# A change to a kernel

A Trainium2 kernel in Tile. Each change is traced through the code before it is run; then its result is given, and at the end why.

## The inputs

From the reference program:

~~~python
kernel_name = 'mk_conv_preact_d2_conv_nchw512_2547f3'
~~~

The reference program's inputs, by name, type and shape:

~~~text
x: float32 [4, 512, 64, 64]
L0_conv_norm_g: float32 [512]
L0_conv_norm_b: float32 [512]
L0_conv_in_proj_w: float32 [512, 128]
L0_conv_conv_w: float32 [256, 4]
L0_conv_conv_b: float32 [256]
L0_conv_x_proj_w: float32 [40, 256]
L0_conv_dt_proj_w: float32 [256, 8]
L0_conv_dt_proj_b: float32 [256]
L0_conv_A_log: float32 [256, 16]
L0_conv_D_param: float32 [256]
L0_conv_out_proj_w: float32 [128, 256]
L0_conv_proj_w: float32 [512, 512]
L0_conv_proj_b: float32 [512]
L0_conv_skip_scale: float32 [1]
L1_conv_w_qkv: float32 [1536, 512]
L1_conv_b_qkv: float32 [1536]
L1_conv_w_out: float32 [512, 512]
L1_conv_b_out: float32 [512]
~~~

## The kernel

This version passes the check below. Lines that stand in the diff are not repeated here, as marked.

~~~python
from contextlib import ExitStack
import concourse.bass as bass
import concourse.tile as tile
from concourse import mybir
from concourse.masks import make_identity
from concourse._compat import with_exitstack
F32 = mybir.dt.float32
BF16 = mybir.dt.bfloat16
AF = mybir.ActivationFunctionType
ALU = mybir.AluOpType
AX = mybir.AxisListType
P = 128
T = 512
NST = 16
NTAP = 4
RANK = 8
GROUP = 16
HEAD = 64
@with_exitstack
def kernel_body(
    ctx: ExitStack,
    tc: tile.TileContext,
    x: bass.AP,
    norm_g: bass.AP,
    norm_b: bass.AP,
    in_w: bass.AP,
    conv_w: bass.AP,
    conv_b: bass.AP,
    xp_w: bass.AP,
    dt_w: bass.AP,
    dt_b: bass.AP,
    a_log: bass.AP,
    d_par: bass.AP,
    op_w: bass.AP,
    proj_w: bass.AP,
    proj_b: bass.AP,
    skip: bass.AP,
    wqk: bass.AP,
    wv: bass.AP,
    b_qkv: bass.AP,
    w_out: bass.AP,
    b_out: bass.AP,
    out: bass.AP,
):
    nc = tc.nc
    B, C, L = x.shape
    NC = C // P
    NT = L // T
    DI = conv_b.shape[0]
    NH = DI // P
    SUB = T // P
    LANE = 32
    CUT = T - T // 4
    BLK = 32
    KS = P // BLK
    NQ = NST // KS
    NJ = P // BLK
    const = ctx.enter_context(tc.tile_pool(name="const", bufs=1))
    small = ctx.enter_context(tc.tile_pool(name="small", bufs=2))
    wk = ctx.enter_context(tc.tile_pool(name="wk", bufs=2))
    LEAD = 2
    dram = ctx.enter_context(tc.tile_pool(name="dram", bufs=2, space=bass.MemoryType.DRAM))
    ps_y = ctx.enter_context(tc.tile_pool(name="ps_y", bufs=1, space=bass.MemoryType.PSUM))
# ... lines 64 to 75 stand in the diff
        xt = wk.tile([P, NC, T], F32, tag="x", name=name, bufs=3)
        nc.sync.dma_start(xt, src)
        return xt
    def load_x(b, t, why):
# ... lines 80 to 87 stand in the diff
        out=grp, in_=grp, compare_op=ALU.is_ge, fill=0.0, base=0,
        pattern=[[-GROUP, P // GROUP], [0, GROUP]], channel_multiplier=1,
    )
    nc.gpsimd.affine_select(
        out=grp, in_=grp, compare_op=ALU.is_ge, fill=0.0, base=GROUP - 1,
        pattern=[[GROUP, P // GROUP], [0, GROUP]], channel_multiplier=-1,
    )
    grp = grp.rearrange("p g i -> p (g i)")
    sel = const.tile([P, NQ, KS, BLK], BF16, tag="sel", name="sel")
    nc.vector.memset(sel, 0.0)
    for i in range(1, 4):
        r = slice(i * LANE, (i + 1) * LANE)
        nc.vector.tensor_copy(
            sel[r].rearrange("p q k i -> p (q k) i"),
            ident[r, i * LANE : i * LANE + NST].unsqueeze(2).to_broadcast([LANE, NST, BLK]),
        )
    sel = sel.rearrange("p q k i -> p q (k i)")
    minus = const.tile([P, P], BF16, tag="minus", name="minus")
    nc.vector.memset(minus, 0.0)
    nc.vector.tensor_scalar(minus[2 * LANE :, :], ident[2 * LANE :, :], -1.0, None, ALU.mult)
    fold = const.tile([P, BLK], F32, tag="fold", name="fold")
    for k in range(KS):
        r = slice(k * BLK, (k + 1) * BLK)
        nc.vector.tensor_copy(fold[r, :], ident[r, r])
    eps = const.tile([P, 1], F32, tag="eps", name="eps")
    nc.vector.memset(eps, 1e-5)
    mhalf = const.tile([P, NC], F32, tag="mhalf", name="mhalf")
    nc.vector.memset(mhalf, -0.5)
    def column(v, n, name):
        t = const.tile([P, n], F32, tag=name, name=name)
        nc.scalar.dma_start(t, v.rearrange("(c p) -> p c", p=P))
        return t
    def rows(v, t, queue=nc.scalar):
        queue.dma_start(t, v.rearrange("(c p) f -> p c f", p=P))
        return t
    def const_rows(v, name):
        return rows(v, const.tile([P, v.shape[0] // P, v.shape[1]], F32, tag=name, name=name))
    w_cv = const.tile([P, NTAP, DI], F32, tag="w_cv", name="w_cv")
    w_x = wk.tile([P, DI], F32, tag="bx", name="w_x", bufs=3)
    nc.scalar.dma_start(w_x, in_w[:, 0:DI])
    conv_bc = wk.tile([P, NTAP, DI], F32, tag="h", name="conv_bc", bufs=2)
    nc.scalar.dma_start(conv_bc, conv_w.partition_broadcast(P))
    nc.vector.tensor_tensor(w_cv, conv_bc, w_x.unsqueeze(1).to_broadcast([P, NTAP, DI]), ALU.mult)
    w_z = const.tile([P, DI], F32, tag="w_z", name="w_z")
    nc.scalar.dma_start(w_z, in_w[:, DI : 2 * DI])
    cb = column(conv_b, NH, "cb")
    w_xp = const.tile([P, NH, P], F32, tag="w_xp", name="w_xp")
    nc.vector.memset(w_xp, 0.0)
    for i in range(1, 4):
        nc.scalar.dma_start(
            w_xp[:, :, i * LANE : i * LANE + NST],
            xp_w[:, RANK + NST : RANK + 2 * NST].rearrange("(c p) f -> p c f", p=P),
        )
    nc.scalar.dma_start(
# ... lines 142 to 149 stand in the diff
    for e in range(NH):
        nc.vector.tensor_scalar(dg[:, e, :], ident, dpar[:, e : e + 1], None, ALU.mult)
    g_sb = column(norm_g, NC, "g_sb")
    b_sb = column(norm_b, NC, "b_sb")
    a_sb = rows(a_log, wk.tile([P, NH, NST], F32, tag="sq", name="a_sb", bufs=4))
    w_op = const_rows(op_w, "w_op")
    sk = const.tile([P, 1], F32, tag="sk", name="sk")
    nc.scalar.dma_start(sk, skip.partition_broadcast(P))
    w_pr = const_rows(proj_w, "w_pr")
    pb = column(proj_b, NC, "pb")
    w_qk = const_rows(wqk, "w_qk")
    bqk = const.tile([P, 2 * C], BF16, tag="bqk", name="bqk")
    b_all = wk.tile([P, 2 * C], F32, tag="bx", name="b_all", bufs=3)
    nc.scalar.dma_start(b_all, b_qkv[0 : 2 * C].partition_broadcast(P))
    bv = column(b_qkv[2 * C : 3 * C], NC, "bv")
    bo = column(b_out, NC, "bo")
    nc.vector.tensor_copy(bqk, b_all)
    for i in (2, 3):
        r = slice(i * LANE, P)
        nc.vector.tensor_tensor(b_all[r, :], b_all[r, :], bqk[r, :], ALU.subtract)
        nc.vector.tensor_copy(bqk[r, :], b_all[r, :])
    a_k = wk.tile([P, NH, KS, NQ], F32, tag="sq", name="a_k", bufs=4)
    nc.scalar.activation(a_k, a_sb.rearrange("p e (q k) -> p e k q", k=KS), AF.Exp)
    nc.vector.tensor_scalar(a_k, a_k, -1.0, None, ALU.mult)
    a_t = const.tile([P, NH, NJ, NQ], F32, tag="a_t", name="a_t")
    for k in range(KS):
        for j in range(NJ):
            nc.sync.dma_start(
                a_t[k * BLK : (k + 1) * BLK, :, j, :], a_k[j * BLK : (j + 1) * BLK, :, k, :]
            )
    for o in range(NC):
        pw = work_bank(f"pw_{o}")
        for c in range(NC):
            mm(
                pw[:, 0:1], w_pr[:, c, o * P : (o + 1) * P], b_sb[:, c : c + 1],
                start=(c == 0), stop=(c == NC - 1),
            )
        nc.vector.tensor_tensor(pb[:, o : o + 1], pb[:, o : o + 1], pw[:, 0:1], ALU.add)
    for c in range(NC):
        nc.vector.tensor_scalar(w_pr[:, c, :], w_pr[:, c, :], g_sb[:, c : c + 1], None, ALU.mult)
    def stats_tile(name):
        return small.tile([P, NC, NT, 6], F32, tag="stats", name=name)
    def stats_end(stats, name):
        mv = small.tile([P, NC, 2], F32, tag="mv", name=f"mv_{name}")
        for c in range(NC):
            nc.vector.bn_aggr(mv[:, c, :], stats[:, c, :, :].rearrange("p t s -> p (t s)"))
        cm = small.tile([P, NC], F32, tag="cm", name=f"cm_{name}")
        nc.vector.tensor_copy(cm, mv[:, :, 0])
        pm = work_bank(f"pm_{name}")
        mm(pm[:, 0:NC], grp, cm, start=True, stop=True)
        gm = small.tile([P, NC], F32, tag="gm", name=f"gm_{name}")
        nc.vector.tensor_copy(gm, pm[:, 0:NC])
        dev = small.tile([P, NC], F32, tag="dev", name=f"dev_{name}")
        nc.vector.tensor_tensor(dev, cm, gm, ALU.subtract)
        nc.vector.tensor_tensor(dev, dev, dev, ALU.mult)
        nc.vector.tensor_tensor(dev, dev, mv[:, :, 1], ALU.add)
        pv = work_bank(f"pv_{name}")
# ... lines 207 to 212 stand in the diff
        nc.vector.tensor_scalar(ngm, gm, -1.0, None, ALU.mult)
        nc.vector.tensor_tensor(off, ngm, gr, ALU.mult)
        return gr, off, ngm
    def group_norm(dst, xt, norm):
        gr, off, _ = norm
        for c in range(NC):
            nc.scalar.activation(
# ... lines 220 to 253 stand in the diff
                nc.scalar.activation(
                    v[:, c, :], v[:, c, :], AF.Identity,
# ... lines 256 to 266 stand in the diff
            nc.gpsimd.tensor_copy(xn[:, :, 0 : NTAP - 1], prev_pad)
        yield from group_norm(body, body, norm)
        yield from layer_norm(body, f"a_{b}_{t}", True)
        nc.gpsimd.tensor_copy(pad, xn[:, :, T : T + NTAP - 1])
    def projected(ym, stats, x1, b, t):
# ... lines 272 to 327 stand in the diff
        d_rows = dram.tile([P, NH, T], F32, tag=f"d_rows{v}", name=f"d_rows{v}_{nm}")
        nc.sync.dma_start(d_rows, f["both"][:, v])
        f["d_rows", v] = d_rows
    def spread(f, e, nm):
        d = wk.tile([P, 2, NJ, T], F32, tag="d_all", name=f"d_all_{nm}_{e}")
        for v in range(2):
            src = f["d_rows", v].rearrange("(j i) e t -> i e j t", i=BLK)[:, e]
            for k in range(KS):
                nc.sync.dma_start(d[k * BLK : (k + 1) * BLK, v], src)
        f["d_all", e] = d
    def mixers(f, nm):
        pd = work_bank(f"pd_{nm}")
        for e in range(NH):
# ... lines 341 to 357 stand in the diff
    BEHIND = [s + 1 for s in AWAY]
    def place(g):
        n, r = divmod(g, SLOTS)
# ... lines 361 to 384 stand in the diff
        dAs[k] = ps_d.tile([P, T], F32, tag="dA", name=f"dA_{k}")
        nc.scalar.activation(
            dAs[k], fs[n]["d_all", e][:, 0, j, :], AF.Exp, scale=a_t[:, e, j, q : q + 1]
        )
    def drive(g):
        n, e, q, jj = place(g)
        bxs[g] = wk.tile([P, 2, T], F32, tag="bx", name=f"bx_{g}", bufs=3)
        nc.gpsimd.tensor_tensor(
            bxs[g], fs[n]["d_all", e][:, 1, jj * 2 : jj * 2 + 2, :], bc(b_all[g // JJ], 2), ALU.mult
        )
    def slot(g, last, after):
        n, e, q, jj = place(g)
        b, t, c = steps[n]
        if g + 2 < last:
            drive(g + 2)
# ... lines 400 to 405 stand in the diff
            j = jj * 2 + i
            nc.vector.tensor_tensor_scan(
                h[:, j, :], dAs.pop(2 * g + i), bxs[g][:, i, :],
                0.0 if t == 0 else st[:, c, e, q, j : j + 1], ALU.mult, ALU.add,
            )
            if 2 * g + i + LEAD < 2 * last:
                decay(2 * g + i + LEAD)
            if i == 0 and g and (g - 1) % SLOTS not in BEHIND:
                product(g - 1, last)
        del bxs[g]
        if jj == JJ - 1:
            nc.gpsimd.tensor_copy(st[:, c, e, q, :], h[:, :, T - 1])
            nc.gpsimd.tensor_tensor(
                h[:, :, CUT:], h[:, :, CUT:], bc(c_sb.pop(g // JJ), NJ), ALU.mult
            )
        if g % SLOTS in BEHIND:
            product(g, last)
        after()
    def product(g, last):
# ... lines 425 to 432 stand in the diff
            fold_states(g)
    def fold_states(g):
        n, e, q, _ = place(g)
        if q == 0:
            ys[n, e] = ps_y.tile([P, T], F32, tag="y", name=f"y_{n}_{e}")
            mm(ys[n, e], dg[:, e, :], fs[n]["xz"][:, 0, e, :], start=True, stop=False)
        h = hs.pop(g // JJ)
# ... lines 440 to 453 stand in the diff
            mm(f["po"], w_op[:, e, :], f["xz"][:, 1, e, :], start=(e == 0), stop=(e == NH - 1))
# ... lines 455 to 460 stand in the diff
            yield
            for c in range(NC):
                nc.vector.bn_stats(stats[:, c, t, :], xt[:, c, :])
                if c % 2:
# ... lines 465 to 485 stand in the diff
                        start=True, stop=False,
                    )
                    for c in range(NC):
                        mm(
# ... lines 490 to 549 stand in the diff
                    pm[:, 0:1], m2[:, p, o * P : (o + 1) * P], bv[:, p : p + 1],
                    start=(p == 0), stop=False,
                )
            for m in range(NC):
                mm(
# ... lines 555 to 581 stand in the diff
    fs = [{} for _ in steps]
    xn, pads = {}, {}
    norms, stats1, x1s = {}, {}, {}
    st = const.tile([P, NC, NH, NQ, NJ], F32, tag="st", name="st")
    def run(pieces):
        for _ in pieces:
            pass
    def input_norm(b):
        stats = stats_tile(f"st0_{b}")
        yield from stats0(stats, b)
        norms[b] = stats_end(stats, f"a{b}")
        yield
    def tile_norm(b, t):
        xn[b, t] = wk.tile([P, NC, NTAP - 1 + T], F32, tag="xn", name=f"xn_{b}_{t}", bufs=3)
        pads[b, t] = small.tile([P, NC, NTAP - 1], F32, tag="pad", name=f"pad_{b}_{t}")
        yield from normed(
            xn[b, t], pads[b, t], pads[b, t - 1] if t else None, b, t, norms[b]
        )
    def leave(b, t):
        if t == 0:
            stats1[b] = stats_tile(f"st1_{b}")
            x1s[b] = [
                dram.tile([P, NC, T], F32, tag="x1", name=f"x1_{b}_{i}", bufs=3 * NT)
                for i in range(NT)
            ]
        ym = xn[b, t][:, :, NTAP - 1 : NTAP - 1 + T]
        yield from projected(ym, stats1[b], x1s[b][t], b, t)
        if t == NT - 1:
            yield
            norms[b, 1] = stats_end(stats1[b], f"b{b}")
            add_to(rest, attention(b, x1s[b], norms[b, 1]))
            yield
    def step_inputs(n):
        b, t, c = steps[n]
# ... lines 616 to 631 stand in the diff
    run(tile_norm(0, 0))
    for n in range(2):
        run(step_inputs(n))
        silu(n)
    run(mixers(fs[0], names[0]))
    time_banks(fs[0], names[0])
    time_steps(fs[0], names[0])
    for v in range(2):
        to_rows(fs[0], v, names[0])
    spread(fs[0], 0, names[0])
    run(mixers(fs[1], names[1]))
# ... lines 643 to 655 stand in the diff
            nxt = fs[n + 1] if n + 1 < N else None
# ... lines 657 to 725 stand in the diff
    with_skip(fs[N - 1], xn[B - 1, NT - 1], NC - 1)
    add_to(late, leave(B - 1, NT - 1))
    while late or rest:
        one(late) or one(rest)
def kernel(**inputs):
    import numpy as _np
    import concourse.bacc as _bacc
    import concourse.tile as _tile
    from concourse import mybir as _mybir
    from concourse.bass_utils import run_bass_kernel_spmd as _run
    a = {k: _np.asarray(v) for k, v in inputs.items()}
    x = a["x"]
    n_b, n_c, hh, ww = x.shape
    l0 = {k[8:]: v for k, v in a.items() if k.startswith("L0_conv_")}
    l1 = {k[8:]: v for k, v in a.items() if k.startswith("L1_conv_")}
    heads = n_c // HEAD
    laid = {
        "x": x.reshape(n_b, n_c, hh * ww),
        "norm_g": l0["norm_g"],
        "norm_b": l0["norm_b"],
        "in_w": l0["in_proj_w"].T,
        "conv_w": l0["conv_w"].T,
        "conv_b": l0["conv_b"],
        "xp_w": l0["x_proj_w"].T,
        "dt_w": l0["dt_proj_w"].T,
        "dt_b": l0["dt_proj_b"],
        "a_log": l0["A_log"],
        "d_par": l0["D_param"],
        "op_w": l0["out_proj_w"].T,
        "proj_w": l0["proj_w"].T,
        "proj_b": l0["proj_b"],
        "skip": l0["skip_scale"],
        "wqk": l1["w_qkv"][: 2 * n_c].T,
        "wv": l1["w_qkv"][2 * n_c :],
        "b_qkv": l1["b_qkv"],
        "w_out": l1["w_out"].reshape(n_c, HEAD, heads).transpose(2, 1, 0).reshape(n_c, n_c),
        "b_out": l1["b_out"],
    }
    nc = _bacc.Bacc("TRN2", target_bir_lowering=False, num_devices=1)
    arrays, args = {}, []
    for name, v in laid.items():
        v = _np.ascontiguousarray(v)
        arrays[f"in_{name}_dram"] = v
        args.append(
            nc.dram_tensor(f"in_{name}_dram", v.shape, _mybir.dt.from_np(v.dtype), kind="ExternalInput").ap()
        )
    args.append(
        nc.dram_tensor("out_0_dram", (n_b, n_c, hh * ww), _mybir.dt.from_np(_np.dtype("float32")), kind="ExternalOutput").ap()
    )
    with _tile.TileContext(nc) as tc:
        kernel_body(tc, *args)
    r = _run(nc, [arrays], core_ids=[0])
    return r.results[0]["out_0_dram"].reshape(n_b, n_c, hh, ww)
~~~

## The check

Each version is built for the chip and then run in the instruction-level simulator with its race detector on. The run must end, and the outputs must be finite and agree with the reference within bounds. A version can fail by a data race, a semaphore race, a deadlock, NaN or inf, wrong values, a read of memory that it has not written, or a refusal by the build. The simulator fills memory that was never written with NaN and refuses most reads of bytes that still belong to an earlier tile. Tile gives a tile its slot at its first write; tiles of one tag take their slots in the order in which the code first writes them, while other ready work may be reordered; a deadlock over slots is found when the kernel is built.

## Change 1, to the kernel above

~~~diff
--- before.py
+++ after.py
@@ -64,12 +64,36 @@
     ps_c = ctx.enter_context(tc.tile_pool(name="ps_c", bufs=1, space=bass.MemoryType.PSUM))
     ps_d = ctx.enter_context(tc.tile_pool(name="ps_d", bufs=LEAD, space=bass.MemoryType.PSUM))
     ps_w = ctx.enter_context(tc.tile_pool(name="ps_w", bufs=4, space=bass.MemoryType.PSUM))
+    BANKS = 4
+    held, now, due = [0], [None], []
     def work_bank(name):
+        held[0] += 1
         return ps_w.tile([P, T], F32, tag="w", name=name)
+    def free(n=1):
+        held[0] -= n
+    def later(n, what):
+        done = []
+        def both():
+            what()
+            done.append(True)
+        if now[0] is None:
+            both()
+        else:
+            due.append((now[0] + n, both))
+        return done
+    def until(*done):
+        while not all(done):
+            yield "wait"
+    def pause(n):
+        return until(later(n, lambda: None))
+    def room():
+        while now[0] is not None and held[0] >= limit[0]:
+            yield "wait"
+    limit, norming = [BANKS], []
     def cols(v, b):
         return v[b].rearrange("(c p) l -> p c l", p=P)
-    def mm(out_, lhsT, rhs, **how):
-        work["mm"] += (0.25 if rhs.dtype == BF16 else 1.0) * rhs.shape[-1] / T
+    def mm(out_, lhsT, rhs, abreast=1, **how):
+        work["mm"] += (0.25 if rhs.dtype == BF16 else 1.0) * rhs.shape[-1] / T / abreast
         nc.tensor.matmul(out_, lhsT, rhs, **how)
     work = {"mm": 0.0}
     def load(src, name):
@@ -80,8 +104,12 @@
         return load(cols(x, b)[:, :, t * T : (t + 1) * T], f"x{why}_{b}_{t}")
     ident = const.tile([P, P], F32, tag="ident", name="ident")
     make_identity(nc, ident)
-    ones_c = const.tile([P, P], F32, tag="ones_c", name="ones_c")
-    nc.vector.memset(ones_c, 1.0 / C)
+    ones = const.tile([P, LANE], F32, tag="ones", name="ones")
+    nc.vector.memset(ones, 1.0)
+    mean = const.tile([P, 1], F32, tag="mean", name="mean")
+    nc.vector.memset(mean, 0.0)
+    for i in range(NC):
+        nc.vector.memset(mean[i * LANE : i * LANE + 1, :], 1.0 / C)
     grp = const.tile([P, P // GROUP, GROUP], F32, tag="grp", name="grp")
     nc.gpsimd.memset(grp, 1.0 / GROUP)
     nc.gpsimd.affine_select(
@@ -142,8 +170,14 @@
         w_xp[:, :, 0 : RANK + NST],
         xp_w[:, 0 : RANK + NST].rearrange("(c p) f -> p c f", p=P),
     )
-    w_dt = const.tile([RANK, DI], F32, tag="w_dt", name="w_dt")
-    nc.scalar.dma_start(w_dt, dt_w)
+    nc.scalar.dma_start(
+        w_xp[:, :, LANE + NST : LANE + NST + RANK], xp_w[:, 0:RANK].rearrange("(c p) f -> p c f", p=P)
+    )
+    w_dt = const.tile([NH * LANE, P], F32, tag="w_dt", name="w_dt")
+    nc.vector.memset(w_dt, 0.0)
+    for e in range(NH):
+        r = e * (LANE + NST)
+        nc.scalar.dma_start(w_dt[r : r + RANK, :], dt_w[:, e * P : (e + 1) * P])
     dtb = column(dt_b, NH, "dtb")
     dpar = column(d_par, NH, "dpar")
     dg = const.tile([P, NH, P], F32, tag="dg", name="dg")
@@ -207,6 +241,7 @@
         mm(pv[:, 0:NC], grp, dev, start=True, stop=True)
         gr = small.tile([P, NC], F32, tag="gr", name=f"gr_{name}", bufs=4)
         nc.vector.tensor_scalar(gr, pv[:, 0:NC], 1e-5, None, ALU.add)
+        free(2)
         nc.gpsimd.tensor_tensor(gr, gr, mhalf, ALU.pow)
         off = small.tile([P, NC], F32, tag="off", name=f"off_{name}", bufs=4)
         ngm = small.tile([P, NC], F32, tag="ngm", name=f"ngm_{name}", bufs=4)
@@ -220,34 +255,58 @@
                 dst[:, c, :], xt[:, c, :], AF.Identity,
                 bias=off[:, c : c + 1], scale=gr[:, c : c + 1],
             )
-            if c % 2:
-                yield
+            if c == 1:
+                yield "free"
+        yield
     def bc(v, n):
         return v.unsqueeze(1).to_broadcast([P, n, v.shape[-1]])
     def layer_norm(v, name, gained):
-        mu = work_bank(f"mu_{name}")
-        for c in range(NC):
-            mm(mu, ones_c, v[:, c, :], start=(c == 0), stop=(c == NC - 1))
-            if c % 2:
-                yield
+        def means(parts, what, when):
+            yield from room()
+            sums = work_bank(f"{what}_sums_{name}")
+            for c in range(NC):
+                mm(
+                    sums[c * LANE : (c + 1) * LANE, :], ones, parts[c],
+                    start=True, stop=True, abreast=NC,
+                )
+            got = wk.tile([P, T], F32, tag="sq", name=f"{what}_got_{name}", bufs=4)
+            def take():
+                nc.scalar.copy(got, sums)
+                free()
+            copied = later(2, take)
+            yield
+            yield from until(copied)
+            yield when
+            yield from room()
+            bank = work_bank(f"{what}_{name}")
+            mm(bank, mean.to_broadcast([P, P]), got, start=True, stop=True)
+            return bank
+        while norming:
+            yield "wait"
+        norming.append(name)
+        mu = yield from means([v[:, c, :] for c in range(NC)], "mu", "one ahead")
         yield "wide"
         nc.vector.tensor_tensor(v, v, bc(mu, NC), ALU.subtract)
+        free()
+        yield "free"
+        sqs = []
+        for c in range(NC):
+            sqs.append(wk.tile([P, T], F32, tag="sq", name=f"sq_{name}_{c}", bufs=4))
+            nc.scalar.activation(sqs[c], v[:, c, :], AF.Square)
+            if c == 1:
+                yield "free"
+        var = yield from means(sqs, "var", "two ahead")
+        rs = wk.tile([P, T], F32, tag="sq", name=f"rs_{name}", bufs=4)
+        def root():
+            nc.scalar.activation(rs, var, AF.Ln, bias=eps)
+            nc.scalar.activation(var, rs, AF.Exp, scale=-0.5)
+        rooted = later(2, root)
         yield
-        var = work_bank(f"var_{name}")
-        sqs = []
-        for c in range(NC + 2):
-            if c < NC:
-                sqs.append(wk.tile([P, T], F32, tag="sq", name=f"sq_{name}_{c}", bufs=4))
-                nc.scalar.activation(sqs[c], v[:, c, :], AF.Square)
-            if c >= 2:
-                mm(var, ones_c, sqs[c - 2], start=(c == 2), stop=(c == NC + 1))
-            if c % 2:
-                yield
-        rs = wk.tile([P, T], F32, tag="sq", name=f"rs_{name}", bufs=4)
-        nc.scalar.activation(rs, var, AF.Ln, bias=eps)
-        nc.scalar.activation(var, rs, AF.Exp, scale=-0.5)
+        yield from until(rooted)
         yield "wide"
         nc.vector.tensor_tensor(v, v, bc(var, NC), ALU.mult)
+        free()
+        norming.clear()
         yield
         if gained:
             for c in range(NC):
@@ -256,11 +315,11 @@
                     bias=b_sb[:, c : c + 1], scale=g_sb[:, c : c + 1],
                 )
                 if c % 2:
-                    yield
+                    yield "free"
     def normed(xn, pad, prev_pad, b, t, norm):
         body = xn[:, :, NTAP - 1 : NTAP - 1 + T]
         nc.sync.dma_start(body, cols(x, b)[:, :, t * T : (t + 1) * T])
-        yield
+        yield "free"
         if prev_pad is None:
             nc.gpsimd.memset(xn[:, :, 0 : NTAP - 1], 0.0)
         else:
@@ -272,56 +331,67 @@
         nm = f"{b}_{t}"
         yield from layer_norm(ym, f"b_{nm}", False)
         xt = load_x(b, t, "r")
-        pp = [None] * NC
-        def take(o):
+        taken = []
+        def take(o, pp):
             nc.vector.scalar_tensor_tensor(
-                xt[:, o, :], pp[o], pb[:, o : o + 1], xt[:, o, :], ALU.add, ALU.add
+                xt[:, o, :], pp, pb[:, o : o + 1], xt[:, o, :], ALU.add, ALU.add
             )
             nc.vector.bn_stats(stats[:, o, t, :], xt[:, o, :])
+            free()
         for o in range(NC):
-            pp[o] = work_bank(f"pp_{nm}_{o}")
+            yield from room()
+            pp = work_bank(f"pp_{nm}_{o}")
             for c in range(NC):
                 mm(
-                    pp[o], w_pr[:, c, o * P : (o + 1) * P], ym[:, c, :],
+                    pp, w_pr[:, c, o * P : (o + 1) * P], ym[:, c, :],
                     start=(c == 0), stop=(c == NC - 1),
                 )
-                if c == NC - 1 and o:
-                    take(o - 1)
-                if c % 2:
-                    yield
-        yield
-        take(NC - 1)
+                if c == 1:
+                    yield "more"
+            taken.append(later(2, lambda o=o, pp=pp: take(o, pp)))
+            yield
+        yield from until(*taken)
         nc.sync.dma_start(x1, xt)
     def inputs(f, xn, c, nm):
         xz = f["xz"] = wk.tile([P, 2, NH, T], F32, tag="xz", name=f"xz_{nm}", bufs=3)
         pc = [None] * NH
-        for e in range(NH):
-            pc[e] = work_bank(f"pc_{nm}_{e}")
-            for k in range(NTAP):
+        def taps(e, ks):
+            for k in ks:
                 mm(
                     pc[e], w_cv[:, k, e * P : (e + 1) * P], xn[:, c, k : k + T],
                     start=(k == 0), stop=(k == NTAP - 1),
                 )
-            yield
+        def take(e):
             nc.scalar.activation(xz[:, 0, e, :], pc[e], AF.Identity, bias=cb[:, e : e + 1])
-        pz = [None] * NH
+            free()
         for e in range(NH):
-            pz[e] = work_bank(f"pz_{nm}_{e}")
+            pc[e] = work_bank(f"pc_{nm}_{e}")
+            taps(e, range(NTAP // 2))
+            yield
+            taps(e, range(NTAP // 2, NTAP))
+            later(2, lambda e=e: take(e))
+            yield
+        for e in range(NH):
+            pz = work_bank(f"pz_{nm}_{e}")
             mm(
-                pz[e], w_z[:, e * P : (e + 1) * P], xn[:, c, NTAP - 1 : NTAP - 1 + T],
+                pz, w_z[:, e * P : (e + 1) * P], xn[:, c, NTAP - 1 : NTAP - 1 + T],
                 start=True, stop=True,
             )
-            yield
-            nc.scalar.copy(xz[:, 1, e, :], pz[e])
+            def take_z(e=e, pz=pz):
+                nc.scalar.copy(xz[:, 1, e, :], pz)
+                free()
+            later(2, take_z)
     def time_banks(f, nm):
         f["pt"] = [work_bank(f"pt_{nm}_{e}") for e in range(NH)]
         for e in range(NH):
-            mm(f["pt"][e], w_dt[:, e * P : (e + 1) * P], f["dtr"][0:RANK, :], start=True, stop=True)
+            r = slice(e * LANE, (e + 1) * LANE)
+            mm(f["pt"][e], w_dt[r, :], f["dtr"][r, :], start=True, stop=True, abreast=NH)
     def time_steps(f, nm):
         for e in range(NH):
             nc.scalar.activation(
                 f["both"][:, 0, e, :], f["pt"][e], AF.Softplus, bias=dtb[:, e : e + 1]
             )
+        free(NH)
     def to_rows(f, v, nm):
         if v:
             nc.gpsimd.tensor_tensor(f["both"][:, 1], f["both"][:, 0], f["xz"][:, 0], ALU.mult)
@@ -341,17 +411,22 @@
             mm(pd, w_xp[:, e, :], f["xz"][:, 0, e, :], start=(e == 0), stop=(e == NH - 1))
         yield
         f["both"] = wk.tile([P, 2, NH, T], F32, tag="dt", name=f"dt_{nm}", bufs=1)
-        dtr = f["dtr"] = f["both"][0 : RANK + NST, 1, NH - 1, :]
-        nc.scalar.copy(dtr, pd[0 : RANK + NST, :])
+        dtr = f["dtr"] = f["both"][0 : 2 * LANE, 1, NH - 1, :]
+        nc.scalar.copy(dtr, pd[0 : 2 * LANE, :])
         b_rows = f["b_rows"] = dram.tile([NST, T], F32, tag="b_rows", name=f"b_rows_{nm}", bufs=3)
-        nc.sync.dma_start(b_rows, dtr[RANK:, :])
-        parts = f["parts"] = wk.tile([P, T], BF16, tag="parts", name=f"parts_{nm}", bufs=3)
+        nc.sync.dma_start(b_rows, dtr[RANK : RANK + NST, :])
+        c_rows = f["c_rows"] = dram.tile(
+            [NST, T - CUT], F32, tag="c_rows", name=f"c_rows_{nm}", bufs=3
+        )
+        nc.sync.dma_start(c_rows, dtr[LANE : LANE + NST, CUT:])
+        parts = f["parts"] = wk.tile([P, T], BF16, tag="parts", name=f"parts_{nm}", bufs=2)
         nc.scalar.copy(parts, pd)
         for i in (2, 3):
             yield
             mm(pd, minus, parts, start=False, stop=True, skip_group_check=True)
             yield
             nc.scalar.copy(parts[i * LANE :, :], pd[i * LANE :, :])
+        free()
     JJ = NJ // 2
     SLOTS = NH * NQ * JJ
     AWAY = (2, 10)
@@ -361,24 +436,24 @@
         e, r = divmod(r, NQ * JJ)
         return n, e, *divmod(r, JJ)
     b_all, c_all, c_sb, dAs, bxs, hs, ys = {}, {}, {}, {}, {}, {}, {}
+    def for_states(dst, rows_, q):
+        nc.sync.dma_start(
+            dst.rearrange("(k i) t -> k i t", k=KS),
+            rows_[q * KS : (q + 1) * KS, :].unsqueeze(1).to_broadcast([KS, BLK, dst.shape[-1]]),
+        )
     def b_row(g):
         n, e, q, _ = place(g)
-        got = wk.tile([P, T], F32, tag="b_all", name=f"b_all_{g}", bufs=3)
-        for k in range(KS):
-            nc.sync.dma_start(
-                got[k * BLK : (k + 1) * BLK, :],
-                fs[n]["b_rows"][q * KS + k, :].partition_broadcast(BLK),
-            )
-        b_all[g // JJ] = got
+        b_all[g // JJ] = wk.tile([P, T], F32, tag="b_all", name=f"b_all_{g}", bufs=3)
+        for_states(b_all[g // JJ], fs[n]["b_rows"], q)
+    def c_tail(g):
+        n, e, q, _ = place(g)
+        c_sb[g // JJ] = wk.tile([P, T - CUT], F32, tag="c_sb", name=f"c_sb_{g}", bufs=2)
+        for_states(c_sb[g // JJ], fs[n]["c_rows"], q)
     def c_row(g):
         n, e, q, _ = place(g)
         got = ps_c.tile([P, T], F32, tag="c", name=f"c_all_{g}")
         mm(got, sel[:, q, :], fs[n]["parts"], start=True, stop=True)
         c_all[g // JJ] = got
-    def c_copy(g):
-        got = wk.tile([P, T - CUT], F32, tag="c_sb", name=f"c_sb_{g}")
-        nc.scalar.copy(got, c_all[g // JJ][:, CUT:])
-        c_sb[g // JJ] = got
     def decay(k):
         n, e, q, jj = place(k // 2)
         j = jj * 2 + k % 2
@@ -400,6 +475,8 @@
         if jj == 0:
             if g + 3 * JJ < last:
                 b_row(g + 3 * JJ)
+            if g + JJ < last:
+                c_tail(g + JJ)
             hs[g // JJ] = wk.tile([P, NJ, T], F32, tag="h", name=f"h_{g}", bufs=2)
         h = hs[g // JJ]
         for i in range(2):
@@ -425,8 +502,6 @@
         _, _, _, jj = place(g)
         own = hs[g // JJ][:, jj * 2 : jj * 2 + 2, :CUT]
         nc.vector.tensor_tensor(own, own, bc(c_all[g // JJ][:, :CUT], 2), ALU.mult)
-        if jj == 0:
-            c_copy(g)
         if jj == JJ - 1:
             if g + 1 < last:
                 c_row(g + 1)
@@ -440,14 +515,14 @@
         for j in range(NJ):
             mm(
                 ys[n, e][j * BLK : (j + 1) * BLK, :], fold, h[:, j, :],
-                start=False, stop=(q == NQ - 1),
-            )
-        work["mm"] -= 2
+                start=False, stop=(q == NQ - 1), abreast=NJ,
+            )
     def take_y(f, n, e):
-        f["y", e] = wk.tile([P, T], F32, tag="sq", name=f"y_sb_{n}_{e}", bufs=4)
-        nc.scalar.copy(f["y", e], ys.pop((n, e)))
+        nc.scalar.copy(f["xz"][:, 0, e, :], ys.pop((n, e)))
     def gate(f, e):
-        nc.gpsimd.tensor_tensor(f["xz"][:, 1, e, :], f["xz"][:, 1, e, :], f["y", e], ALU.mult)
+        nc.gpsimd.tensor_tensor(
+            f["xz"][:, 1, e, :], f["xz"][:, 1, e, :], f["xz"][:, 0, e, :], ALU.mult
+        )
     def out_proj(f, nm):
         f["po"] = work_bank(f"po_{nm}")
         for e in range(NH):
@@ -455,6 +530,7 @@
     def with_skip(f, xn, c):
         v = xn[:, c, NTAP - 1 : NTAP - 1 + T]
         nc.vector.scalar_tensor_tensor(v, v, sk, f["po"], ALU.mult, ALU.add)
+        free()
     def stats0(stats, b):
         for t in range(NT):
             xt = load_x(b, t, "s")
@@ -465,21 +541,28 @@
                     yield
     def attention(b, x1s, norm):
         both = wk.tile([P, NC, C], F32, tag="m3", name=f"kq_{b}", bufs=1)
-        kq = both[:, 0, :].rearrange("p (c d) -> p c d", c=NC)
+        kq = both[:, 0, 0 : C // 2].rearrange("p (c d) -> p c d", c=NC)
         qk = both[:, 1:3, :].rearrange("p j c -> p (j c)")
-        pk = None
-        def add(first):
+        def relu(j, pq):
+            nc.scalar.activation(qk[:, j * C : (j + 1) * C], pq, AF.Relu)
+            free()
+        def add(pk, first):
             if first:
                 nc.vector.tensor_copy(kq, pk)
             else:
                 nc.vector.tensor_tensor(kq, pk, kq, ALU.add)
+            free()
         for t in range(NT):
             gn = load(x1s[t], f"xa_{b}_{t}")
             yield
+            yield from pause(2)
+            yield "free"
             yield from group_norm(gn, gn, norm)
             for u in range(SUB):
                 nm = f"{b}_{t}_{u}"
+                ready = []
                 for j in range(2):
+                    yield from room()
                     pq = work_bank(f"pq_{nm}_{j}")
                     mm(
                         pq, sel[:, 0, 0:1].to_broadcast([P, P]), bqk[:, j * C : (j + 1) * C],
@@ -490,60 +573,76 @@
                             pq, gn[:, c, u * P : (u + 1) * P], w_qk[:, c, j * C : (j + 1) * C],
                             start=False, stop=(c == NC - 1),
                         )
-                        if c == 1 and j == 0 and pk is not None:
-                            add(t == 0 and u == 1)
-                        if c % 2:
-                            yield
-                    nc.scalar.activation(qk[:, j * C : (j + 1) * C], pq, AF.Relu)
+                        if c == 1:
+                            yield "more"
+                    ready.append(later(2, lambda j=j, pq=pq: relu(j, pq)))
+                    yield
+                yield from until(*ready)
+                yield from room()
+                pk = work_bank(f"pk_{nm}")[:, 0 : C // 2].rearrange("p (c d) -> p c d", c=NC)
+                for p in range(NC):
+                    for i in range(P // HEAD):
+                        r = slice(p * P + i * HEAD, p * P + (i + 1) * HEAD)
+                        mm(
+                            pk[i * HEAD : (i + 1) * HEAD, p, :], qk[:, r], qk[:, C:][:, r],
+                            start=(p == 0), stop=(p == NC - 1), skip_group_check=True,
+                        )
+                added = later(2, lambda pk=pk, first=(t + u == 0): add(pk, first))
                 yield
-                pk = work_bank(f"pk_{nm}").rearrange("p (c d) -> p c d", c=NC)
-                for p in range(NC):
-                    mm(
-                        pk[:, p, :], qk[:, p * P : (p + 1) * P],
-                        qk[:, C + p * P : C + (p + 1) * P],
-                        start=(p == 0), stop=(p == NC - 1), skip_group_check=True,
-                    )
-                yield
-        yield
-        add(False)
+        yield from until(added)
         w_o = rows(w_out, wk.tile([P, NC, C], F32, tag="x", name=f"w_o_{b}", bufs=3), nc.sync)
         w_v = rows(wv, wk.tile([P, NC, C], F32, tag="x", name=f"w_v_{b}", bufs=3), nc.sync)
-        kqn = wk.tile([P, NC, P], F32, tag="sq", name=f"kqn_{b}", bufs=4)
+        kqn = wk.tile([P, NC, P], F32, tag="res", name=f"kqn_{b}", bufs=1)
         nc.gpsimd.memset(kqn, 0.0)
         nrm = small.tile([P, NC], F32, tag="nrm", name=f"nrm_{b}")
-        for i in range(P // HEAD):
-            r = slice(i * HEAD, (i + 1) * HEAD)
-            nc.vector.tensor_reduce(nrm[r, :], kq[r, :, r], AX.X, ALU.add)
+        nc.vector.tensor_reduce(nrm, kq, AX.X, ALU.add)
         nc.vector.tensor_scalar(nrm, nrm, 1e-6, None, ALU.add)
         nc.vector.reciprocal(nrm, nrm)
         for i in range(P // HEAD):
             r = slice(i * HEAD, (i + 1) * HEAD)
             nc.vector.tensor_tensor(
-                kqn[r, :, r], kq[r, :, r],
+                kqn[r, :, r], kq[r, :, :],
                 nrm[r, :].unsqueeze(2).to_broadcast([HEAD, NC, HEAD]), ALU.mult,
             )
         yield
         m2 = wk.tile([P, NC, C], F32, tag="x", name=f"m2_{b}", bufs=3)
+        taken = []
+        def take2(p, pm):
+            nc.scalar.copy(m2[:, p, :], pm)
+            free()
         for p in range(NC):
+            yield from room()
             pm = work_bank(f"pm2_{b}_{p}")
             mm(pm, kqn[:, p, :], w_o[:, p, :], start=True, stop=True)
-            yield
-            nc.scalar.copy(m2[:, p, :], pm)
-        yield
+            taken.append(later(2, lambda p=p, pm=pm: take2(p, pm)))
+            yield
+        yield from until(*taken)
         gr, _, ngm = norm
         m3 = wk.tile([P, NC, C], F32, tag="m3", name=f"m3_{b}", bufs=1)
+        taken = []
+        def take3(m, pm):
+            nc.scalar.activation(m3[:, m, :], pm, AF.Copy, scale=gr[:, m : m + 1])
+            free()
         for m in range(NC):
+            yield from room()
             pm = work_bank(f"pm3_{b}_{m}")
             for p in range(NC):
                 mm(
                     pm, w_v[:, p, m * P : (m + 1) * P], m2[:, p, :],
                     start=(p == 0), stop=(p == NC - 1),
                 )
-                if p % 2:
-                    yield
-            nc.scalar.activation(m3[:, m, :], pm, AF.Copy, scale=gr[:, m : m + 1])
+                if p == 1:
+                    yield "more"
+            taken.append(later(2, lambda m=m, pm=pm: take3(m, pm)))
+            yield
+        yield from until(*taken)
         ob = small.tile([P, NC], F32, tag="ob", name=f"ob_{b}")
+        taken = []
+        def offset(o, pm):
+            nc.vector.tensor_tensor(ob[:, o : o + 1], pm[:, 0:1], bo[:, o : o + 1], ALU.add)
+            free()
         for o in range(NC):
+            yield from room()
             pm = work_bank(f"pob_{b}_{o}")
             for p in range(NC):
                 mm(
@@ -555,27 +654,33 @@
                     pm[:, 0:1], m3[:, m, o * P : (o + 1) * P], ngm[:, m : m + 1],
                     start=False, stop=(m == NC - 1),
                 )
-            yield
-            yield
-            nc.vector.tensor_tensor(ob[:, o : o + 1], pm[:, 0:1], bo[:, o : o + 1], ALU.add)
+            taken.append(later(2, lambda o=o, pm=pm: offset(o, pm)))
+            yield
+        yield from until(*taken)
         for o in range(NC):
             r = slice(o * P, (o + 1) * P)
             nc.vector.tensor_tensor(m3[:, o, r], m3[:, o, r], ident, ALU.add)
+        def store(t, o, pp):
+            res = wk.tile([P, T], F32, tag="res", name=f"res_{b}_{t}_{o}", bufs=1)
+            nc.scalar.activation(res, pp, AF.Identity, bias=ob[:, o : o + 1])
+            nc.sync.dma_start(cols(out, b)[:, o, t * T : (t + 1) * T], res)
+            free()
         for t in range(NT):
             x1 = load(x1s[t], f"xb_{b}_{t}")
             yield
+            yield from pause(2)
             for o in range(NC):
+                yield from room()
                 pp = work_bank(f"pr_{b}_{t}_{o}")
                 for m in range(NC):
                     mm(
                         pp, m3[:, m, o * P : (o + 1) * P], x1[:, m, :],
                         start=(m == 0), stop=(m == NC - 1),
                     )
-                    if m % 2:
-                        yield
-                res = wk.tile([P, T], F32, tag="sq", name=f"res_{b}_{t}_{o}", bufs=4)
-                nc.scalar.activation(res, pp, AF.Identity, bias=ob[:, o : o + 1])
-                nc.sync.dma_start(cols(out, b)[:, o, t * T : (t + 1) * T], res)
+                    if m == 1:
+                        yield "more"
+                later(2, lambda t=t, o=o, pp=pp: store(t, o, pp))
+                yield
     steps = [(b, t, c) for b in range(B) for t in range(NT) for c in range(NC)]
     N = len(steps)
     names = [f"{b}_{t}_{c}" for b, t, c in steps]
@@ -616,16 +721,17 @@
         return inputs(fs[n], xn[b, t], c, names[n])
     def silu(n):
         nc.scalar.activation(fs[n]["xz"], fs[n]["xz"], AF.Silu)
-    late, rest, light = [], [], []
+    ahead, late, rest, light = [], [], [], []
     def add_to(queue, pieces):
         queue.append([pieces, None])
-    def one(queue, wide=True):
+    ANYWHERE = ("wide", "one ahead", "two ahead")
+    def one(queue, may=ANYWHERE):
         while queue:
-            if queue[0][1] and not wide:
+            if queue[0][1] not in (None, "wait", "more", "free") and queue[0][1] not in may:
                 return False
             queue[0][1] = next(queue[0][0], queue)
             if queue[0][1] is not queue:
-                return True
+                return queue[0][1] != "wait"
             queue.pop(0)
         return False
     run(input_norm(0))
@@ -643,13 +749,14 @@
     nc.scalar.preload_act_table_set("natural_log_exp_and_others")
     for g in range(0, 3 * JJ, JJ):
         b_row(g)
+    c_tail(0)
     c_row(0)
     for g in range(2):
         drive(g)
     for k in range(LEAD):
         decay(k)
     with tc.manual_schedule():
-        credit, mix = 0.0, iter(())
+        credit, mix, held[0] = 0.0, iter(()), 0
         for n, (b, t, c) in enumerate(steps):
             f, nm = fs[n], names[n]
             before = fs[n - 1] if n else None
@@ -657,69 +764,77 @@
             front = step_inputs(n + 2) if n + 2 < N else iter(())
             last_mix, mix = mix, mixers(fs[n + 2], names[n + 2]) if n + 2 < N else iter(())
             if c == 0 and (t + 1 < NT or b + 1 < B):
-                add_to(late, tile_norm(b, t + 1) if t + 1 < NT else tile_norm(b + 1, 0))
+                add_to(ahead, tile_norm(b, t + 1) if t + 1 < NT else tile_norm(b + 1, 0))
             if c == 0 and t == 0 and b + 1 < B:
                 add_to(light, input_norm(b + 1))
-            if c == 2:
-                while late and (b, t + 1) in xn and late[0][0].__name__ == "tile_norm":
-                    one(late)
+            assert c != 2 or not ahead
             for s in range(SLOTS):
                 def after():
                     nonlocal credit
                     start = work["mm"]
+                    now[0] = n * SLOTS + s
+                    for what in [w for at, w in due if at <= now[0]]:
+                        what()
+                    due[:] = [d for d in due if d[0] > now[0]]
                     if s == 0 and before is not None:
                         take_y(before, n - 1, 1)
                     if s == SLOTS // 2:
                         take_y(f, n, 0)
+                    if s < 3:
+                        next(last_mix, None)
                     if s == 1:
                         spread(f, 1, nm)
                         if before is not None:
                             gate(before, 1)
                         if nxt is not None:
                             time_banks(nxt, names[n + 1])
-                    if s == 2:
+                    if s == 2 and nxt is not None:
+                        nc.scalar.preload_act_table_set("softplus")
+                        time_steps(nxt, names[n + 1])
+                        nc.scalar.preload_act_table_set("natural_log_exp_and_others")
+                    if s in (2, 4, 5, 6, 7):
+                        next(front, None)
+                    if s == 3 and nxt is not None:
+                        to_rows(nxt, 0, names[n + 1])
+                        to_rows(nxt, 1, names[n + 1])
+                    if s == 3 and before is not None:
+                        out_proj(before, names[n - 1])
+                    if s == 9:
+                        gate(f, 0)
                         if nxt is not None:
-                            nc.scalar.preload_act_table_set("softplus")
-                            time_steps(nxt, names[n + 1])
-                            nc.scalar.preload_act_table_set("natural_log_exp_and_others")
-                        if before is not None:
-                            out_proj(before, names[n - 1])
-                    if s == 0:
-                        next(last_mix, None)
-                    if s == 10 and before is not None:
+                            spread(nxt, 0, names[n + 1])
+                    if s == 5 and before is not None:
                         pb_, pt_, pc_ = steps[n - 1]
                         with_skip(before, xn[pb_, pt_], pc_)
                         if pc_ == NC - 1:
                             add_to(late, leave(pb_, pt_))
-                    if s == 3:
-                        if nxt is not None:
-                            to_rows(nxt, 0, names[n + 1])
-                            to_rows(nxt, 1, names[n + 1])
-                    if 3 <= s < 8:
-                        next(front, None)
                     if s == 10 and n + 2 < N:
                         silu(n + 2)
                         nc.scalar.preload_act_table_set("natural_log_exp_and_others")
-                    if s == 9:
-                        gate(f, 0)
-                        if nxt is not None:
-                            spread(nxt, 0, names[n + 1])
-                    if s >= 11:
+                    if s >= 13:
                         next(mix, None)
-                    if s in AWAY:
-                        if not (late and late[0][1] and one(late)):
-                            one(light)
-                        credit = 0.0
-                        return
-                    credit = min(credit + 3.2 - (work["mm"] - start), 3.2)
-                    for queue in (late, rest):
-                        if credit > 0:
+                    may = [
+                        what for k, what in ((0, "wide"), (1, "one ahead"), (2, "two ahead"))
+                        if any(a - 2 * k <= s <= a - k for a in AWAY) or (k == 2 and s >= SLOTS - 2)
+                    ]
+                    if s in AWAY and not any(q and q[0][1] == "wide" for q in (ahead, late)):
+                        one(light)
+                    limit[0] = 2 if s in (SLOTS - 1, 0, 5, 6) else BANKS - 1
+                    credit = min(credit + 2.8 - (work["mm"] - start), 2.8)
+                    busy = False
+                    for queue in (ahead, late, rest):
+                        kind = queue[0][1] if queue else None
+                        if queue is ahead or kind == "free" or credit > 0 or kind == "more" and not busy:
                             start = work["mm"]
-                            one(queue, wide=False)
+                            one(queue, ANYWHERE if queue is ahead and (c, s) > (1, 4) else may)
                             credit -= work["mm"] - start
+                            busy = busy or work["mm"] - start > 1
                 slot(n * SLOTS + s, N * SLOTS, after)
             fs[n - 1].clear() if n else None
         product(N * SLOTS - 1, N * SLOTS)
+        now[0] = None
+        for _, what in due:
+            what()
     take_y(fs[N - 1], N - 1, 1)
     gate(fs[N - 1], 1)
     out_proj(fs[N - 1], names[N - 1])
~~~

### Trace

**Step 1. The diff, in its order.**
- Bookkeeping: `held`, `later`, `until`, `room`, `limit`, `norming` around `ps_w` (4 banks, tag "w").
- Constants: `ones` [128,32] and `mean` [128,1] replace `ones_c`. `w_xp` gains columns 48..55. `w_dt` becomes [64,128].
- `stats_end` frees 2. `layer_norm` takes sums in column quadrants and a second matmul.
- `projected`, `inputs` and `attention` defer their PSUM reads by two slots.
- `time_banks` uses two row tiles. `mixers` adds the DRAM tag "c_rows", and `parts` goes to bufs=2.
- `b_row` and `c_tail` each use one DMA. `c_copy` goes away.
- `take_y` writes `xz[:, 0, e]`.
- Attention: `kq` shrinks to 64 columns per head pair, and tag "res" is new.
- Driver: an `ahead` queue, windows, limits and a changed slot table.

**Step 2. dt rows.** NH=2 (the row sum `e * (LANE + NST)` gives 0 and 48). `w_dt` is zeroed, then rows 0..7 and 48..55 are written. `w_xp` is zeroed too, so `pd` rows are: 0..7 dt, 8..23 B, 32..47 C, 48..55 dt, 64..79 and 96..111 C. For e=1, `w_dt[32:64]` meets `dtr[32:64]`; C meets zeros and dt meets its weights. The two row tiles write different banks, since `f["pt"]` holds two tiles. `sel` is zero on rows 48..55 because the identity slice stops at 16 columns. The values are right.

**Step 3. Layer norm.** `sums[c*32:(c+1)*32]` gets the sum of chunk c, each with `start=True`. The Trainium skill (PSUM) states that zero regions are per bank and quadrant, so the four groups do not clear each other. `got` is written on all 128 partitions. `mean` is 1/C at rows 0, 32, 64, 96 and 0 elsewhere, so the bank holds the mean on every partition. Tag "sq" (4): mu's `got`, then four squares, then var's `got`, which is written after the matmuls that read the squares. `norming` keeps a second norm out. It closes.

**Step 4. Attention product.** For p=0, i=0 and 1, `start=True` clears quadrants 0-1 and 2-3. For p=1..3 the columns are new, their bits are clear and they overwrite. `kq[r, :, :]` is the old diagonal block, and the reduction over 64 columns matches the old one. `first=(t + u == 0)` selects one copy. `until(added)` precedes the use.

**Step 5. Is `parts` with 2 buffers too few?** SLOTS = 2·4·2 = 16. `mix` advances at s=13,14,15 and then 0,1,2, six resumptions, which fits its five yields and the end. `parts` of n+2 is written at s=14. The last `c_row` of step n comes from `product(13)` within slot 14, before `after()`. Step n+1 holds the other buffer, so the order fits exactly.

**Step 6. `xz` reuse.** `dg` reads `xz[:,0,e]` at q=0, and `take_y` writes it after q=3 is folded (s=8 for e=0, the next s=0 for e=1). `to_rows` read it one step earlier. The three `xz` buffers: `out_proj(before)` at s=3 is the last read of n-1, and the first `take` for n+2 is due at s=6. `front` resumes at 2,4,5,6,7; the pz copies are due at 9 and `silu` is at 10. All are in order.

**Step 7. Can five work banks be live?**
- s=1: `pd` plus two `pt`, so only one queue bank may remain. Limit 2 holds at s=15 and 0. Two banks opened at s=14: the first finishes at s=15 and frees at s=1 before `time_banks`; the second may remain. Total 4.
- s=5: pc0, po, pc1 and one queue bank. Two banks opened at s=2: late finishes at s=3 and is due at 5, ahead of `front`; rest finishes at s=4 and is due at 6. Total 4.
- s=7: pc1, two pz and one norm bank. Limit 2 at s=5 and 6 prevents more.
- s=13: limit 3 plus `pd` gives 4.

`stats_end` counts 2, yet `pm` is read before `pv` is written. No fifth bank was found.

**Step 8. The assertion `c != 2 or not ahead`.** The tile norm starts at c=0, s=0. Sums at s=3 to 6, mu at s=8 or 9, wide at 10, squares at 11-12, var by c=1, s=2, then `ANYWHERE` from s=5. It ends near c=1, s=9. A missed window at s=10 would make it tight. The usual path likely holds, though this is not proved for every tile.

**Step 9. The merged DMA.** `dst.rearrange("(k i) t -> k i t", k=KS)` makes an SBUF destination with steps of 32 partitions, then 1 partition, then elements. The Trainium skill (DMA) warns that a later dim which steps whole partitions builds and runs, yet on the chip mis-addresses. Taken so, rows 1..31 of each block would stay unwritten and GpSimd's multiplies would read them. The same skill describes flat indexing as how a pattern itself names those bytes. The check runs in the simulator, and no printed line says which reading it takes. Under flat indexing the 128 rows are covered exactly, with source row q·4+k repeated 32 times. This stays open, the largest doubt.

**Step 10. Tag "x", 3 buffers.** Attention holds `w_o`, `w_v` and `m2`, while `projected` also loads `xt` there. If `xt` falls between `w_v` and `m2` in the code, `m2`'s copy on ScalarE waits for an `xt` whose last reader is issued later. Whether they meet depends on NT and on credits; the printed lines do not fix it. The old code had the same three holders, with other timing.

**Step 11. `c_sb`, `c_rows`, "res", space.** `c_tail(g + JJ)` is issued one group ahead, and the group before it popped its tile. With 2 buffers that fits. `c_rows` of n+1 was written at s=14 of step n-1. "res" takes `kqn`, then each `res` in turn. SBUF grows by 2048 and shrinks by about 1.9 KiB.

**Step 12. Forecast.** The arithmetic and bank counts close. The riskiest new access is the `for_states` destination; only a flat reading of its pattern closes it. After that come slot waits on tag "x" and the assertion. A pass is the likelier outcome.

Verdict before the run: it passes the check (chance of passing: 62 in 100).

### Result

The version deadlocked.

~~~text
DeadlockException: Deadlock detected!
Tile m2_0_22189 (needed by I-22228, InstTensorCopy from kernel.py::611) is waiting for a slot of tag 'x' of pool 'wk' (bufs=3); all of that tag's slots are held by w_o_0_22162, w_v_0_22164, xr_1_5_22157.
Tile bx_947_22279 (needed by I-22280, InstTensorTensor from kernel.py::467) is waiting for a slot of tag 'bx' of pool 'wk' (bufs=3); all of that tag's slots are held by bx_944_22206, bx_945_22242, bx_946_22256.
If the tiles on a line above must be live at the same time, raise bufs= for their tag or give some of them another tag.
  line 890, in kernel: with _tile.TileContext(nc) as tc:
~~~

## Trying a fix

Step 10 found it: `m2_0`, first written by `take2`'s ScalarE copy (I-22228), lacks a "x" slot because `w_o_0`, `w_v_0` and `xr_1_5` hold all three. The `bx_947` line likely follows. Attention must stop needing its third slot; each `w_o[:, p, :]` is dead after its matmul, so it can hold `m2`.

~~~diff
--- before.py
+++ after.py
@@ -606,5 +606,5 @@
             )
         yield
-        m2 = wk.tile([P, NC, C], F32, tag="x", name=f"m2_{b}", bufs=3)
+        m2 = w_o
         taken = []
         def take2(p, pm):
~~~

Each copy follows the only matmul that reads its slice of `w_o`, and the m3 products start after all four copies, so the values stay. Attention then holds two "x" slots, which leaves one for the single open `xr` tile. No space or bank is added. The stop came at `bx_947`, under half way through the 2048 slots, so slot waits can still hide behind it; the `for_states` destination and work bank waits remain unproved. Chance of passing: 80 in 100.

The patched version was refused by the build.

~~~text
ValueError: I-426: the build refuses the DMA traced at kernel.py:440. Dim 1 of its destination access pattern on b_all_0_425, [[16384, 4], [512, 32], [1, 512]] ([step, count] in elements), steps 1 partition, but only dim 0's step may select partitions of SB. Step partitions in dim 0 only: reorder the other side of the copy instead, or issue one DMA for each step of dim 1.
  line 892, in kernel: r = _run(nc, [arrays], core_ids=[0])
~~~

### A second try, on top of the first

The "x" deadlock is gone: the run now reaches the build's refusal of another fault, which it hid and step 9 left open. I-426 is `for_states` filling `b_all_0`. Its `dst.rearrange("(k i) t -> k i t", k=KS)` turns rows of 512 elements into [[16384, 4], [512, 32], [1, 512]]: dim 0 steps 32 partitions, and dim 1 steps one, where only dim 0 may select partitions. The merged DMA of change 1 brought this in, and `c_tail` sends `c_sb` through the same helper, so its destination is wrong likewise. A repair has to write each block of 32 partitions through dim 0 alone, from DRAM row `q * KS + k`. One DMA per `k` inside `for_states` does so for both callers and keeps `c_rows` and `c_tail`. The other changed DMAs printed slice partitions in dim 0 only.

~~~diff
--- before.py
+++ after.py
@@ -438,8 +438,9 @@
     b_all, c_all, c_sb, dAs, bxs, hs, ys = {}, {}, {}, {}, {}, {}, {}
     def for_states(dst, rows_, q):
-        nc.sync.dma_start(
-            dst.rearrange("(k i) t -> k i t", k=KS),
-            rows_[q * KS : (q + 1) * KS, :].unsqueeze(1).to_broadcast([KS, BLK, dst.shape[-1]]),
-        )
+        for k in range(KS):
+            nc.sync.dma_start(
+                dst[k * BLK : (k + 1) * BLK, :],
+                rows_[q * KS + k, :].partition_broadcast(BLK),
+            )
     def b_row(g):
         n, e, q, _ = place(g)
~~~

The four DMAs write partitions 0 to 127 once each, in the form that the passing kernel used for `b_all`; `c_sb` differs only in its 128 columns. Tiles and slots stay as they were. The sync queue carries three more DMAs per fill, in the same order, so no new wait closes a cycle. The simulated values and races of the new norm, row tiles and attention product have not yet been reached, and they are the remaining risk. Chance of passing: 85 in 100.

The patched version passed the check.

The run confirms that both patches together build and pass in the simulator; it was not run on a chip. They cure both faults. `take2` now overwrites the copy of `w_out` that `w_o` holds, slice by slice, and later code does not read that copy. `for_states` gives up the merged DMA in `b_row` and `c_tail`; `c_rows` stays. No count guards `load` against `light`, `late` and `rest` together, so a timing with more claimants could still stall; a guard there would mend it. "Step 10 found it" is right on the tag, but its order was another: `xr_1_5` has the lowest id of the three holders.

## Why change 1 failed

By the check's text, a tile takes its slot at its first write. By the code, that write sits in ScalarE's order, so what ScalarE issues after it, the decays that the scans read among it, also waits. A slot whose release needs any of that work cannot arrive. Nothing guarded tag "x" before the change either; likely only the timing of the pieces kept the four claimants apart.

The second fault has its own rule. The Trainium skill (SBUF) states that an operand takes its partitions from dim 0 alone and that every later dim steps elements along the partition, and its DMA page carries the rule over to SBUF-side DMA patterns. The build enforces it here. Before the change, `b_row` kept to it with one DMA per block of 32 partitions.

On a chip. The build stops while the instructions are being ordered, so no program exists and nothing reaches a chip.

The trace in hindsight. Step 10 named the right tag, then left it as "depends on NT and on credits" and forecast a pass. Its condition was too narrow: it asked whether `xt` falls "between `w_v` and `m2`". The ids suggest that `xr_1_5` came before both weights, which is enough to leave no slot for `m2`.

The printed code showed the gap. `room()` guards the banks of `ps_w`, while `load` and the `wk.tile` calls for `w_o`, `w_v` and `m2` have no count. The queues `late` and `rest` are both advanced in the same `after()`, so attention of batch 0 can run beside `projected` of batch 1. The diff also spreads both over more slots with `later(2, ...)` and `until`. "The old code had the same three holders" was no closure.

Step 9 was right to rank the merged DMA as the largest doubt. The deadlock hid it, and the first try's run showed the refusal. The step allowed that flat indexing might close it, though it had the skill's rule in hand: with dim 0 at 32 partitions and dim 1 at one, the pattern breaks that rule however the simulator reads it. That was ground to forecast a failure. The patched version passes with one DMA per `k`.

To carry over. When a change retimes interleaved pieces under a manual schedule, add up for each tag the tiles that all queues can hold at once. If the sum exceeds `bufs` and no guard blocks the load, do not trust the timing. A wait for a slot is harmless in itself; it becomes a deadlock where no holder can be released without work that stands behind the waiting write. Check too that each SBUF side of a DMA steps partitions in dim 0 only.
